# A change to a kernel

A Trainium2 kernel in raw Bass. Each change is traced through the code before it is run; then its result is given, and at the end why.

## The reference

~~~python
import numpy as np
import jax
import jax.numpy as jnp
def _softmax(x, axis=-1):
    return jax.nn.softmax(x, axis=axis)
def _gelu(x):
    return jax.nn.gelu(x, approximate=True)
def _silu(x):
    return jax.nn.silu(x)
def _sigmoid(x):
    return jax.nn.sigmoid(x)
def _layernorm(x, axis=-1, eps=1e-05):
    m = jnp.mean(x, axis=axis, keepdims=True)
    v = jnp.var(x, axis=axis, keepdims=True)
    return (x - m) / jnp.sqrt(v + eps)
def _scatter_add(tgt, idx, src, axis=0):
    return tgt.at[idx].add(src)
def _segment_sum(src, seg, n):
    return jax.ops.segment_sum(src, seg, n)
kernel_name = 'mk_gnn_ffn_d1_gnn_r8_071fa7'
def setup_inputs(seed: int=0):
    np.random.seed(seed)
    _w = jnp.asarray
    def _rec_inputs():
        import jax
        import jax.numpy as jnp
        _gk = jax.random.key(seed)
        x = -0.0003713 + 1 * jax.random.normal(jax.random.fold_in(_gk, 1), (6250, 256), jnp.float32)
        src = jax.random.randint(jax.random.fold_in(_gk, 2), (100000,), 0, 6250, jnp.int32)
        dst = jnp.minimum((6250 * jax.random.uniform(jax.random.fold_in(_gk, 3), (100000,)) ** 2.0).astype(jnp.int32), 49999)
        _o = jnp.argsort(dst, stable=True)
        src = src[_o]
        dst = dst[_o]
        edge_attr_96 = -4.21973e-05 + 0.999841 * jax.random.normal(jax.random.fold_in(_gk, 12), (100000, 96), jnp.float32)
        return (x, src, dst, edge_attr_96)
    x, src, dst, edge_attr_96 = _rec_inputs()
    def _L0_gnn_setup():
        import jax, jax.numpy as jnp
        import numpy as np
        N_NODES = 6250
        N_EDGES = 100000
        EDGE_F = 96
        NODE_F = 256
        GLOB_F = 64
        HIDDEN = 1024
        N_GRAPHS = 8
        MLP_IN = NODE_F + 3 * EDGE_F + GLOB_F
        key = jax.random.key(seed)
        ks = jax.random.split(key, 9)
        x = jax.random.normal(ks[0], (N_NODES, NODE_F), dtype=jnp.float32)
        edge_attr = jax.random.normal(ks[1], (N_EDGES, EDGE_F), dtype=jnp.float32)
        u = jax.random.normal(ks[2], (N_GRAPHS, GLOB_F), dtype=jnp.float32)
        W1 = jax.random.normal(ks[3], (MLP_IN, HIDDEN), dtype=jnp.float32) * (1.0 / np.sqrt(MLP_IN))
        b1 = jax.random.normal(ks[4], (HIDDEN,), dtype=jnp.float32) * 0.01
        W2 = jax.random.normal(ks[5], (HIDDEN, NODE_F), dtype=jnp.float32) * (1.0 / np.sqrt(HIDDEN))
        b2 = jax.random.normal(ks[6], (NODE_F,), dtype=jnp.float32) * 0.01
        edge_index = jax.random.randint(ks[7], (2, N_EDGES), 0, N_NODES, dtype=jnp.int64 if jax.config.jax_enable_x64 else jnp.int32)
        batch = jnp.sort(jax.random.randint(ks[8], (N_NODES,), 0, N_GRAPHS, dtype=jnp.int32))
        return {'x': x, 'edge_attr': edge_attr, 'u': u, 'W1': W1, 'b1': b1, 'W2': W2, 'b2': b2, 'edge_index': edge_index, 'batch': batch}
    _L0_gnn_all = _L0_gnn_setup()
    _L0_gnn_in = {k: v for k, v in _L0_gnn_all.items() if k in ('u', 'W1', 'b1', 'W2', 'b2')}
    del _L0_gnn_all
    def _L0_ffn_setup():
        import jax, jax.numpy as jnp
        import numpy as np
        B, S, H, F, E, K = (8, 512, 256, 512, 16, 2)
        EPS = 1e-05
        key = jax.random.key(seed)
        ks = jax.random.split(key, 9)
        sc = 0.02
        return {'x': jax.random.normal(ks[0], (B, S, H), dtype=jnp.float32), 'gate_w': jax.random.normal(ks[1], (H, E), dtype=jnp.float32) * sc, 'gate_b': jnp.zeros((E,), dtype=jnp.float32), 'w1': jax.random.normal(ks[2], (E, H, F), dtype=jnp.float32) * sc, 'b1': jnp.zeros((E, F), dtype=jnp.float32), 'w2': jax.random.normal(ks[3], (E, F, H), dtype=jnp.float32) * sc, 'b2': jnp.zeros((E, H), dtype=jnp.float32), 'gamma': jnp.ones((H,), dtype=jnp.float32), 'beta': jnp.zeros((H,), dtype=jnp.float32)}
    _L0_ffn_all = _L0_ffn_setup()
    _L0_ffn_in = {k: v for k, v in _L0_ffn_all.items() if k in ('gate_w', 'gate_b', 'w1', 'b1', 'w2', 'b2', 'gamma', 'beta')}
    del _L0_ffn_all
    return {'x': x, 'src': src, 'dst': dst, 'edge_attr_96': edge_attr_96, 'L0_gnn_u': _L0_gnn_in['u'], 'L0_gnn_W1': _L0_gnn_in['W1'], 'L0_gnn_b1': _L0_gnn_in['b1'], 'L0_gnn_W2': _L0_gnn_in['W2'], 'L0_gnn_b2': _L0_gnn_in['b2'], 'L0_ffn_gate_w': _L0_ffn_in['gate_w'], 'L0_ffn_gate_b': _L0_ffn_in['gate_b'], 'L0_ffn_w1': _L0_ffn_in['w1'], 'L0_ffn_b1': _L0_ffn_in['b1'], 'L0_ffn_w2': _L0_ffn_in['w2'], 'L0_ffn_b2': _L0_ffn_in['b2'], 'L0_ffn_gamma': _L0_ffn_in['gamma'], 'L0_ffn_beta': _L0_ffn_in['beta']}
def reference(x, src, dst, edge_attr_96, L0_gnn_u, L0_gnn_W1, L0_gnn_b1, L0_gnn_W2, L0_gnn_b2, L0_ffn_gate_w, L0_ffn_gate_b, L0_ffn_w1, L0_ffn_b1, L0_ffn_w2, L0_ffn_b2, L0_ffn_gamma, L0_ffn_beta):
    import jax
    import jax.numpy as jnp
    def _L0_gnn_ref(x, edge_attr, u, W1, b1, W2, b2, edge_index, batch):
        import jax, jax.numpy as jnp
        import numpy as np
        N_NODES = 6250
        N_EDGES = 100000
        EDGE_F = 96
        NODE_F = 256
        GLOB_F = 64
        HIDDEN = 1024
        N_GRAPHS = 8
        MLP_IN = NODE_F + 3 * EDGE_F + GLOB_F
        col = edge_index[1]
        n = x.shape[0]
        out1 = jax.ops.segment_sum(edge_attr, col, num_segments=n)
        cnt = jax.ops.segment_sum(jnp.ones((edge_attr.shape[0], 1), edge_attr.dtype), col, num_segments=n)
        out2 = jax.ops.segment_max(edge_attr, col, num_segments=n)
        out2 = jnp.where(cnt > 0, out2, jnp.zeros_like(out2))
        out3 = out1 / jnp.maximum(cnt, 1.0)
        h = jnp.concatenate([x, out1, out2, out3, u[batch]], axis=1)
        h = jax.nn.relu(h @ W1 + b1) @ W2 + b2
        return h + x
    def _L0_ffn_ref(x, gate_w, gate_b, w1, b1, w2, b2, gamma, beta):
        import jax, jax.numpy as jnp
        import numpy as np
        B, S, H, F, E, K = (8, 512, 256, 512, 16, 2)
        EPS = 1e-05
        gate_logits = x @ gate_w + gate_b
        topk_vals, topk_idx = jax.lax.top_k(gate_logits, K)
        topk_w = jax.nn.softmax(topk_vals, axis=-1)
        h = jax.nn.relu(jnp.einsum('bsh,ehf->bsef', x, w1) + b1)
        expert_out = jnp.einsum('bsef,efh->bseh', h, w2) + b2
        sel = jnp.take_along_axis(expert_out, topk_idx[:, :, :, None], axis=2)
        moe = jnp.sum(topk_w[..., None] * sel, axis=2)
        y = x + moe
        mu = jnp.mean(y, axis=-1, keepdims=True)
        var = jnp.var(y, axis=-1, keepdims=True)
        return (y - mu) / jnp.sqrt(var + EPS) * gamma + beta
    edge_index = jnp.stack([src, dst])
    batch0 = jnp.zeros((6250,), jnp.int32)
    x = x + _L0_gnn_ref(_layernorm(x, axis=-1), edge_attr_96, L0_gnn_u, L0_gnn_W1, L0_gnn_b1, L0_gnn_W2, L0_gnn_b2, edge_index, batch0)
    x = x + _L0_ffn_ref(_layernorm(x, axis=-1)[None], L0_ffn_gate_w, L0_ffn_gate_b, L0_ffn_w1, L0_ffn_b1, L0_ffn_w2, L0_ffn_b2, L0_ffn_gamma, L0_ffn_beta)[0]
    return x
_drawn_inputs = setup_inputs
def setup_inputs(seed=0):
    import zlib
    import numpy as np
    out = dict(_drawn_inputs(seed))
    spreads = {'L0_ffn_gate_b': (0.0, 0.384),
     'L0_ffn_b1': (0.0, 0.8),
     'L0_ffn_b2': (0.0, 0.367),
     'L0_ffn_gamma': (1.0, 0.2),
     'L0_ffn_beta': (0.0, 0.274)}
    factors = {'L0_gnn_b1': 8.0, 'L0_gnn_b2': 8.0, 'L0_ffn_w1': 3.094}
    for name, (base, spread) in spreads.items():
        noise = np.random.default_rng([zlib.crc32(name.encode()), seed]).standard_normal(out[name].shape)
        drawn = base * np.exp(spread * noise) if base else spread * noise
        out[name] = jnp.asarray(drawn.astype(out[name].dtype))
    for name, factor in factors.items():
        out[name] = (out[name] * factor).astype(out[name].dtype)
    return out
~~~

## The kernel

This version passes the check below. Parts that the changes do not touch are left out, as marked.

~~~python
from contextlib import ExitStack
import concourse.bass as bass
from concourse import mybir
ALU = mybir.AluOpType
ACT = mybir.ActivationFunctionType
AX_X = mybir.AxisListType.X
F32 = mybir.dt.float32
I32 = mybir.dt.int32
U32 = mybir.dt.uint32
P = 128
FMAX = 3.4028234663852886e38
EPS = 1e-5
ROUND = 12582912.0
class Area:
    def __init__(self, mem, lo, hi):
        self.mem, self.at, self.hi = mem, lo, hi
    def take(self, *shape, parts=P, dt=F32):
        n = 1
        for s in shape:
            n *= s
        assert self.at + n <= self.hi, (self.at, n, self.hi)
        ap = self.mem[0:parts, self.at:self.at + n]
        self.at += n + n % 2
        if dt is not F32:
            ap = ap.bitcast(dt)
        if len(shape) > 1:
            names = [f"d{i}" for i in range(len(shape))]
            sizes = {k: v for k, v in zip(names[1:], shape[1:])}
            ap = ap.rearrange(f"p ({' '.join(names)}) -> p {' '.join(names)}", **sizes)
        return ap
class Steps:
    def __init__(self, eng, sem, base=0):
        self.eng, self.sem, self.base, self.n = eng, sem, base, 0
    def mark(self, ins):
        ins.then_inc(self.sem, 1)
        self.n += 1
        return self.n
    def wait(self, n=None):
        self.eng.wait_ge(self.sem, self.base + (self.n if n is None else n))
def in_pairs(eng, n, body, ahead=0, first=0):
    pairs = (n - ahead) // 2
    with eng.Fori(first // 2, pairs) as g:
        body(g * 2, g, 0)
        body(g * 2 + 1, g, 1)
    for i in range(2 * pairs, n):
        body(i, i // 2, i % 2)
def after(i, g, b, n=1):
    return i + n, g + (b + n) // 2, (b + n) % 2
def gnn_moe_kernel(nc, x, dst, edge_attr, u, gW1, gb1, gW2, gb2, gate_w, gate_b,
                   ew1, eb1, ew2, eb2, gamma, beta, out):
    N, D = x.shape
    E, EF = edge_attr.shape
    GF = u.shape[1]
    HID = gW1.shape[1]
    NX, _, FF = ew1.shape
    NT = 125
    TILES = N // NT
    MACROS = TILES // 2
    M = 2 * NT
    DC, HC, FC = D // P, HID // P, FF // P
    T = 80
    PIECES = E // T
    CHUNKS = -(-PIECES // P)
    FULL = CHUNKS - 1
# ... lines 65 to 73 stand in the diff
    LAG = 14
    OB = 5
    EJ = NX * TILES
    HID_U = D + 3 * EF
    LINKS = [(lo, min(lo + 512, CHUNKS * P)) for lo in range(0, CHUNKS * P, 512)]
    assert TILES * NT == N and PIECES * T == E and ROWS * ROWE == E and TILES % SB == 0
# ... lines 80 to 86 stand in the diff
    ys_d = nc.dram_tensor("expert_rows", [SLOT_TILES * P, D], F32).ap()
    def by_macro(t):
        return t.rearrange("(i a p) d -> i p a d", a=2, p=NT)
    def by_tile(t):
        return t.rearrange("(i p) d -> i p d", p=NT)
    dst2 = dst.rearrange("(r c) -> r c", c=ROWE)
    dst_rows = dst.rearrange("(q t) -> q t", t=T)
    edges_q = edge_attr.rearrange("(q t) f -> q t f", t=T)
    sum_q = s_sum.rearrange("(q t) f -> q t f", t=T)
    max_q = s_max.rearrange("(q t) f -> q t f", t=T)
    with ExitStack() as ctx:
# ... lines 98 to 104 stand in the diff
        k = Area(mem, 0, KEPT)
        ident = k.take(P)
# ... lines 107 to 113 stand in the diff
        cbias = k.take(HC)
        b2bc = k.take(2, D, parts=NT)
# ... lines 116 to 121 left out
        node = k.take(TILES, parts=NT)
        firsts, inrow, endn, startn, has, cp, cb, rch, tA, tB = (k.take(TILES, parts=NT) for _ in range(10))
# ... lines 124 to 133 stand in the diff
        gatei = k.take(MACROS, parts=1, dt=I32)
        posU = k.take(2, TILES, parts=NT, dt=U32)
        slotU = k.take(SLOT_TILES, dt=U32)
# ... lines 137 to 155 left out
        Lx = [a.take(2, D, parts=NT) for _ in range(2)]
        Ln = [a.take(2, D, parts=NT) for _ in range(2)]
        Lg = [a.take(2, D, parts=NT) for _ in range(2)]
        Lb = [a.take(2, D, parts=NT) for _ in range(2)]
# ... lines 160 to 171 stand in the diff
        GC = [a.take(2, 2 * EF, parts=NT) for _ in range(2)]
        IXn = [a.take(2, 2, parts=NT, dt=U32) for _ in range(2)]
        CS = [a.take(2, EF, parts=NT) for _ in range(2)]
        diff, take_c, take_p = (a.take(2, EF, parts=NT) for _ in range(3))
        RAW = [a.take(2, 2, EF, parts=NT) for _ in range(2)]
        NB = [a.take(2, 3, EF, parts=NT) for _ in range(2)]
# ... lines 178 to 188 stand in the diff
        a = Area(mem, WORK, WORK_END)
        rowI = a.take(ROWS, parts=1, dt=I32)
        rowF = a.take(ROWS, parts=1)
# ... lines 192 to 202 stand in the diff
        a = Area(mem, KEPT, X2T_AT)
        Oa, Ob, Rk, ioe = (a.take(TILES, NX, parts=NT) for _ in range(4))
# ... lines 205 to 231 left out
        def bank(n, lo=0, hi=512, parts=P):
            return ps[0:parts, n * 512 + lo:n * 512 + hi]
# ... lines 234 to 248 stand in the diff
        st_sum = sem("sum_stored")
        st_max = [sem(f"max_stored{i}") for i in range(2)]
        st_car = [sem(f"carry_stored{i}") for i in range(2)]
        chunk_done = sem("chunk_in_dram")
        gathered = [sem(f"gathered{i}") for i in range(2)]
        diffed, picked = sem("diffed"), sem("picked")
        pick_step = sem("pick_step")
# ... lines 256 to 262 stand in the diff
        x2_st = [sem(f"x2_rows_stored{i}") for i in range(2)]
        x2_rows, x2_stored, x2_turned, x2_out, logits, logits_out, eb2_loaded = sem("x2_rows"), sem("x2_stored"), sem("x2_turned"), sem("x2_turned_out"), sem("logits"), sem("logits_out"), sem("eb2_loaded")
# ... lines 265 to 273 left out
        pos_copied, er_read = sem("pos_copied"), sem("combine_rows_read")
# ... lines 275 to 277 left out
        c_step, c_var, c_sd, c_nm, c_norm, c_last, c_out = (sem(f"combine_{n}") for n in ("step", "var", "sd", "shift", "norm", "last", "out"))
# ... lines 279 to 281 left out
        def hold(eng, sem, value):
            eng.wait_ge(sem, value)
            eng.sem_inc(passed, 1)
# ... lines 285 to 292 left out
        def _(sp):
            sp.dma_start(Dst[:, 0:FULL, :], dst_rows[0:FULL * P, :].rearrange("(s p) t -> p s t", p=P)).then_inc(ld_dst, 16)
            sp.dma_start(Dst[0:LASTP, FULL, :], dst_rows[FULL * P:PIECES, :]).then_inc(ld_dst, 16)
            sp.dma_start(Eb[0][:], edges_q[0:P]).then_inc(e_got[0], 16)
            sp.dma_start(rowI, dst2[:, 0:1].rearrange("r o -> o r"), allow_slow_non_contiguous=True).then_inc(ld_dst, 16)
            sp.dma_start(tailI, dst_rows[:, T - 1:T].rearrange("r o -> o r"), allow_slow_non_contiguous=True).then_inc(ld_dst, 16)
            sp.dma_start(Eb[1][:], edges_q[P:2 * P]).then_inc(e_got[1], 16)
            def edge_chunk(s, g, b):
# ... lines 301 to 310 left out
                sp.sem_inc(chunk_done, 1)
                if not isinstance(s, int) or s + 2 < CHUNKS:
                    more = LASTP if isinstance(s, int) and s + 2 == FULL else P
                    sp.dma_start(Eb[b][0:more], edges_q[bass.ds((s + 2) * P, more)]).then_inc(e_got[b], 16)
# ... lines 315 to 319 left out
                expert_weights(e)
# ... lines 321 to 328 stand in the diff
                sp.dma_start(by_macro(x1b_d)[bass.ds(i, 1)], Lb[b]).then_inc(x1b_stored[b], 16)
                sp.wait_ge(x2_rows, i + 1)
# ... lines 331 to 338 stand in the diff
            sp.wait_ge(x1b_stored[0], (MACROS - MACROS // 2 + 1) * 16)
            sp.wait_ge(x1b_stored[1], (MACROS // 2 + 1) * 16)
            sp.wait_ge(x2_st[0], (MACROS - MACROS // 2 + 1) * 16)
            sp.wait_ge(x2_st[1], (MACROS // 2 + 1) * 16)
            sp.sem_inc(x2_stored, 1)
# ... lines 344 to 353 left out
            sp.sem_inc(ys_all, 1)
# ... lines 355 to 369 left out
        def _(pool):
# ... lines 371 to 385 left out
            pool.affine_select(out=upper, in_=upper, compare_op=ALU.is_gt, fill=0.0, base=0,
                               pattern=[[1, NT]], channel_multiplier=-1)
            pool.affine_select(out=shift, in_=shift, compare_op=ALU.not_equal, fill=1.0, base=1,
# ... lines 389 to 402 stand in the diff
            s1.mark(pool.tensor_scalar(rstd, dev2, 1.0 / D, EPS, ALU.mult, ALU.add))
            s1.wait()
# ... lines 405 to 412 stand in the diff
                pool.tensor_copy(IXn[b], IX[:, bass.ds(2 * i, 2), :]).then_inc(ix_copied, 1)
                pool.wait_ge(ix_copied, i + 1)
                hold(pool, chunk_done, level * LEVEL)
                for lv in range(1, LEVELS + 1):
                    edges, pieces = min(E, lv * LEVEL * P * T), min(PIECES, lv * LEVEL * P)
                    with pool.If(level == lv):
                        for a in range(2):
                            last, before = (bass.IndirectOffsetOnAxis(IXn[b][:, a, n:n + 1], 0) for n in range(2))
# ... lines 421 to 427 stand in the diff
                pool.wait_ge(joined, i + 1)
# ... lines 429 to 432 left out
                pool.tensor_tensor(take_p, GM[b], take_p, ALU.mult).then_inc(picked, 1)
                pool.wait_ge(picked, i + 1)
                pool.tensor_tensor(RAW[b][:, :, 1, :], take_c, take_p, ALU.add).then_inc(joined, 1)
# ... lines 436 to 438 left out
            pool.sem_inc(joined, 1)
# ... lines 440 to 443 left out
            def slot_rows(i, g, b):
# ... lines 445 to 447 left out
                pool.indirect_dma_start(out=XG[b], out_offset=None, in_=x2_d,
                                        in_offset=bass.IndirectOffsetOnAxis(slot_now[b], 0)).then_inc(xg_got[b], 16)
            in_pairs(pool, SLOT_TILES, slot_rows)
            pool.wait_ge(ys_all, 1)
            def expert_rows(i, g, b):
# ... lines 453 to 455 left out
                for m in range(CB):
                    for kk in range(2):
                        pool.indirect_dma_start(out=ER[b][:, kk, m, :], out_offset=None, in_=ys_d,
                                                in_offset=bass.IndirectOffsetOnAxis(pos_now[b][:, kk, m:m + 1], 0)).then_inc(er_got[b], 16)
            in_pairs(pool, TILES // CB, expert_rows)
        @block.scalar
# ... lines 462 to 515 stand in the diff
                    act.activation(CS[b][:, a, :], GC[b][:, a, 0:EF], ACT.Identity, scale=cp[:, bass.ds(2 * i + a, 1)])
                hold(act, diffed, i + 1)
                for a in range(2):
                    act.activation(take_p[:, a, :], diff[:, a, :], ACT.Sign, scale=cp[:, bass.ds(2 * i + a, 1)]).then_inc(pick_step, 1)
# ... lines 520 to 522 left out
                act.activation(take_p, take_c, ACT.Identity, bias=ones[0:NT, 0:1], scale=-1.0).then_inc(carried, 1)
            def mask_rows(i, g, b):
                act.wait_ge(joined, i + 2)
# ... lines 526 to 531 stand in the diff
                act.wait_ge(turned, i + 3)
                act.activation(XT[b], bank(0, 0, DC * M).rearrange("p (c n) -> p c n", c=DC), ACT.Identity)
                act.activation(AT[b][:, 0:2, :], bank(1, 0, 2 * M, EF).rearrange("p (s n) -> p s n", s=2), ACT.Identity)
                act.activation(AT[b][:, 2, :], bank(2, 0, M, EF), ACT.Identity).then_inc(turned_out, 1)
            def relu(i, g, hc):
                act.wait_ge(h_psum, i * HC + hc + 1)
                if hc == 0:
                    act.wait_ge(g_psum, 2 * i + 2)
                act.activation(H[:, hc, :], bank(3 + hc % 2, 0, M), ACT.Relu, bias=cbias[:, hc:hc + 1]).then_inc(h_ready, 1)
            def root(r, b):
                act.wait_ge(var2_ready, r + 1)
                act.activation(sd_now[b], mvt2[b][:, :, 1], ACT.Sqrt, bias=epsc[0:NT]).then_inc(sd2_ready, 1)
            def take_x2(r, b):
                act.wait_ge(x2_turned, r + 3)
                act.wait_ge(logits, r + 1)
                act.activation(x2T[b], bank(7, 0, DC * M).rearrange("p (c n) -> p c n", c=DC), ACT.Identity).then_inc(x2_out, 1)
            def take_logits(r, b):
                act.wait_ge(logits, r + 3)
                act.activation(Lo[:, bass.ds(2 * r, 2), :], bank(7, 0, 2 * NX, NT).rearrange("p (a e) -> p a e", a=2),
                               ACT.Identity).then_inc(logits_out, 1)
            def gnn_step(i, g, b, route_too=True):
                more = not isinstance(i, int) or i + 1 < MACROS
# ... lines 554 to 562 left out
                if route_too:
                    take_logits(r, 0)
# ... lines 565 to 583 stand in the diff
            in_pairs(act, LAG, lambda i, g, b: gnn_step(i, g, b, route_too=False))
# ... lines 585 to 595 left out
            def expert_relu(i, g, b):
# ... lines 597 to 599 left out
                for c in range(FC):
                    ins = act.activation(hT[b][:, c, :], bank(4 + b, c * P, (c + 1) * P), ACT.Relu,
                                         bias=eb1c[:, bass.ds(e, 1), c])
                ins.then_inc(h2_ready, 1)
            in_pairs(act, SLOT_TILES, expert_relu)
            def combine_norm(i, g, b):
                act.wait_ge(c_var, i + 1)
                act.activation(sdc[b], mvc[b][:, :, 1], ACT.Sqrt, bias=epsc[0:NT]).then_inc(c_sd, 1)
                act.wait_ge(c_nm, i + 1)
                act.wait_ge(c_last, i + 1)
# ... lines 610 to 614 left out
        def _(pe):
            for sm, n in ((turned, 2), (turned_out, 1), (h_ready, 2), (g_psum, 2), (g_out, 1), (logits, 2), (x2_out, 1), (logits_out, 1),
                          (hot_used, 2), (x2_turned, 2), (xt_psum, 2), (xt_ready, 2), (h1_ready, 2), (h2_ready, 2), (y_psum, 2), (y_ready, 2)):
                pe.sem_inc(sm, n)
            pe.wait_ge(consts, 1)
            pe.wait_ge(heads_f, 1)
            pe.matmul(bank(0, 0, ROWS, NT), ones[0:1, 0:NT], rowF, start=True, stop=True).then_inc(bc_firsts, 1)
# ... lines 622 to 631 left out
            pe.matmul(bank(5, 1, TILES, NT), corner, endn[:, 0:TILES - 1], start=False, stop=True).then_inc(starts_psum, 1)
# ... lines 633 to 643 left out
            def layer1(i, g, b, between=None):
                pe.wait_ge(turned_out, i + 2)
                for hc in range(HC):
                    pe.wait_ge(h_ready, i * HC + hc + 1)
# ... lines 648 to 655 left out
            def layer2(i, g, b, between=None):
                pe.wait_ge(h_ready, i * HC + HC + 2)
# ... lines 658 to 710 left out
            pe.matmul(slots, zeros[0:NT, 0:P], ones[0:NT, 0:SLOT_TILES], start=False, stop=True).then_inc(slots_psum, 1)
# ... lines 712 to 751 left out
            turn_slots(1, 0, 1)
            expert1(0, 0, 0)
# ... lines 754 to 760 stand in the diff
                dve.sem_inc(sm, 16)
            st = Steps(dve, dve_setup)
# ... lines 763 to 784 left out
            def edges(s, g, b):
                parts = LASTP if isinstance(s, int) and s == FULL else P
                now = bass.ds(s, 1)
                dve.wait_ge(e_got[b], (g + 1) * 16)
                dve.wait_ge(st_sum, (s + 1) * 16)
                for f in range(EF):
                    ins = dve.tensor_tensor_scan(out=Sb[0:parts, :, f], data0=Kk[0:parts, now, :].rearrange("p o t -> p (o t)"), data1=Eb[b][0:parts, :, f],
                                                 initial=0.0, op0=ALU.mult, op1=ALU.add)
                ins.then_inc(sum_scanned, 1)
                for f in range(EF):
                    ins = dve.tensor_tensor_scan(out=Eb[b][0:parts, :, f], data0=Kx[0:parts, now, :].rearrange("p o t -> p (o t)"), data1=Eb[b][0:parts, :, f],
                                                 initial=-FMAX, op0=ALU.min, op1=ALU.max)
                ins.then_inc(max_scanned, 1)
                dve.wait_ge(sum_scanned, s + 1)
                dve.wait_ge(max_scanned, s + 1)
                s1 = Steps(dve, carry_step, s * 22)
                for n, rows in enumerate((Sb, Eb[b])):
                    for q in range(4):
                        s1.mark(dve.transpose(CT[b][32 * n:32 * n + 32, :, 32 * q:32 * q + 32],
                                              rows[32 * q:32 * q + 32, T - 1, :].rearrange("p (b c) -> p b c", b=3)))
                s1.wait()
                for n, (mask, o0, o1) in enumerate(((L[0:32], ALU.mult, ALU.add), (L[32:64], ALU.min, ALU.max))):
                    for r in range(3):
                        s1.mark(dve.tensor_tensor_scan(out=CT[b][32 * n:32 * n + 32, r, :], data0=mask[:, bass.ds(s * P, P)], data1=CT[b][32 * n:32 * n + 32, r, :],
                                                       initial=CT[1 - b][32 * n:32 * n + 32, r, P - 1:P], op0=o0, op1=o1))
                s1.wait()
                for n in range(2):
                    for q in range(4):
                        s1.mark(dve.transpose(CR[b][32 * q:32 * q + 32, n, :].rearrange("p (b c) -> p b c", b=3),
                                              CT[b][32 * n:32 * n + 32, :, 32 * q:32 * q + 32]))
                s1.wait()
                assert s1.n == 22
                dve.sem_inc(carry_ready, 1)
# ... lines 818 to 820 left out
            dve.sem_inc(dve_search, 1)
            with dve.Fori(0, TILES) as j:
                dve.wait_ge(dve_search, j + 1)
                dve.scalar_tensor_tensor(out=junk[:, 0:ROWS], in0=bank(0, 0, ROWS, NT), scalar=node[:, bass.ds(j, 1)],
                                         in1=ones[0:NT, 0:ROWS], op0=ALU.is_le, op1=ALU.mult,
                                         accum_out=firsts[:, bass.ds(j, 1)]).then_inc(dve_search, 1)
            dve.wait_ge(dve_search, TILES + 1)
# ... lines 828 to 841 stand in the diff
            op(dve.tensor_tensor(tA, endn, startn, ALU.subtract))
            op(dve.tensor_scalar(has, tA, 1.0, None, ALU.min))
# ... lines 844 to 862 left out
            dve.sem_inc(index_ready, 1)
# ... lines 864 to 874 stand in the diff
                s1.wait()
                s1.mark(dve.tensor_tensor(Lg[b], Lg[b], Lx[b], ALU.add))
                s1.wait()
# ... lines 878 to 889 stand in the diff
                dve.wait_ge(rs2_ready, i + 1)
# ... lines 891 to 897 left out
                dve.sem_inc(ln_read, 1)
# ... lines 899 to 909 left out
            dve.wait_ge(chunk_done, CHUNKS)
# ... lines 911 to 915 left out
            dve.wait_ge(logits_out, MACROS + 1)
# ... lines 917 to 927 left out
            dve.tensor_tensor(both.rearrange("p e j -> p j e"), Oa, Ob, ALU.add).then_inc(prefix_in, 1)
# ... lines 929 to 958 left out
            for kk in range(2):
                def hi_rows(n, g, b, kk=kk):
                    dve.wait_ge(hot_used, n + 1 + kk * (TILES // OB))
                    dve.tensor_tensor(OL[b], spread(numbers[0:NT], 1, OB), spread(loq[:, kk, bass.ds(n * OB, OB)], 2, P), ALU.is_equal)
                    for m in range(OB):
                        j = bass.ds(n * OB + m, 1)
                        ins = dve.scalar_tensor_tensor(out=OH[b][:, m, :], in0=numbers[0:NT, 0:SLOT_TILES], scalar=hiq[:, kk, j],
# ... lines 966 to 969 left out
            dve.tensor_copy(slotU, bank(0, 0, SLOT_TILES)).then_inc(slots_ready, 1)
# ... lines 971 to 974 left out
            dve.sem_inc(dve_free, 1)
            def take_slots(i, g, b):
                dve.wait_ge(xt_psum, i + 3)
                dve.tensor_copy(XgT[b].rearrange("p c n -> p (c n)"), bank(b, 0, DC * P)).then_inc(xt_ready, 1)
            def take_hidden(i, g, b):
                dve.wait_ge(h1_psum, i + 1)
                dve.tensor_copy(hraw[b], bank(2 + b)).then_inc(h1_ready, 1)
            def take_y(i, g, b):
# ... lines 983 to 985 left out
                dve.tensor_tensor(YO[b], bank(6 + b, 0, D), eb2bc[:, bass.ds(e, 1), :].rearrange("p o d -> p (o d)"), ALU.add).then_inc(y_ready, 1)
# ... lines 987 to 997 left out
            def combine(i, g, b):
# ... lines 999 to 1006 left out
                dve.sem_inc(er_read, 1)
# ... lines 1008 to 1013 left out
                dve.sem_inc(c_var, 1)
# ... lines 1015 to 1019 left out
                dve.sem_inc(c_nm, 1)
                assert s1.n == 4 * CB + 2
            def finish(i, g, b):
                dve.wait_ge(c_norm, i + 1)
                dve.wait_ge(out_stored[b], (g + 1) * 16)
                dve.tensor_tensor(Y4[b], Y3[b], spread(gammabc, 1, CB), ALU.mult).then_inc(c_last, 1)
                dve.wait_ge(c_last, i + 3)
# ... lines 1027 to 1054 left out
~~~

## The check

Each version is built for the chip and then run in the instruction-level simulator with its race detector on. The run must end, and the outputs must be finite and agree with the reference within bounds. A version can fail by a data race, a semaphore race, a deadlock, NaN or inf, wrong values, a read of memory that it has not written, or a refusal by the build. The simulator fills memory that was never written with NaN and refuses most reads of bytes that still belong to an earlier tile. The race detector takes semaphore waits and drains, with what follows from them, as order. Queue order serves between TensorE's matmuls and transposes, except in the row-tile case below; on another engine it does not order a compute instruction's write after an earlier compute instruction's read, whatever the distance. It also counts as data races, when nothing orders them, two engines on one PSUM bank and 32-partition quadrant, reads included; two matmuls from different row tiles of one tiling mode into one bank and quadrant; and two Pool instructions in which different Q7 cores both read or both write the same 16 partitions, the cores being counted from each operand's start partition. A wait on an engine's compute instruction covers its earlier compute instructions. Most reads of SBUF or PSUM bytes last written under another tensor's name are refused, padding included.

## Change 1, to the kernel above

~~~diff
--- before.py
+++ after.py
@@ -65,9 +65,10 @@
     LASTP = PIECES - FULL * P
     LEVEL = 1
     LEVELS = CHUNKS // LEVEL
-    ROWS = 250
+    ROWS = 500
     ROWE = E // ROWS
-    SB = 5
+    SB = TILES // 2
+    XB = 10
     SLOT_TILES = (2 * N - NX) // P + NX
     EW = DC * FF + FC * D
     CB = 5
@@ -80,7 +81,6 @@
     s_sum = nc.dram_tensor("run_sum", [E, EF], F32).ap()
     s_max = nc.dram_tensor("run_max", [E, EF], F32).ap()
     carry = nc.dram_tensor("piece_carry", [PIECES, 2 * EF], F32).ap()
-    xln_d = nc.dram_tensor("x_normed", [N, D], F32).ap()
     gnn_d = nc.dram_tensor("gnn_out", [N, D], F32).ap()
     x2_d = nc.dram_tensor("x2_normed", [N, D], F32).ap()
     x1b_d = nc.dram_tensor("x1_plus_beta", [N, D], F32).ap()
@@ -98,7 +98,7 @@
         def sem(name):
             return ctx.enter_context(nc.semaphore(name))
         TOTAL = 53200
-        KEPT = 5000
+        KEPT = 5160
         mem = ctx.enter_context(nc.sbuf_tensor("mem", [P, TOTAL], F32))
         A1 = KEPT + 3 * T * EF
         ROUTE_END = 18400
@@ -107,7 +107,7 @@
         upper = k.take(NT, parts=NT)
         shift = k.take(NT, parts=NT)
         corner = k.take(NT, parts=NT)
-        ones = k.take(ROWE)
+        ones = k.take(ROWS)
         zeros = k.take(P)
         numbers = k.take(P)
         b1col = k.take(HC)
@@ -124,10 +124,9 @@
         wsel = k.take(2, TILES, parts=NT)
         IX = k.take(TILES, 2, parts=NT, dt=U32)
         rowU = k.take(TILES, parts=NT, dt=U32)
-        row_now = [k.take(1, parts=NT, dt=U32) for _ in range(SB)]
         rstd, nmr, rpow = (k.take(TILES, parts=NT) for _ in range(3))
         stat = [k.take(6, parts=NT) for _ in range(4)]
-        sum_now = [k.take(2, parts=NT) for _ in range(2)]
+        sum_now = [k.take(XB, parts=NT) for _ in range(2)]
         nmean, dev2 = (k.take(TILES, parts=NT) for _ in range(2))
         Lo = k.take(TILES, NX, parts=NT)
         gatef = k.take(MACROS, parts=1)
@@ -160,12 +159,14 @@
         X2T_AT = ROUTE_END - 2 * (DC * M + 2 * D)
         EARLY = (LN2 - ROUTE_END) // EW
         a = Area(mem, A1, TOTAL)
+        W_AT = a.at
         W1x = a.take(DC, HID)
         W1a = a.take(3, HID, parts=EF)
+        W2 = a.take(HC, D)
         W1u = a.take(HID, parts=GF)
         u0 = a.take(1, parts=GF)
-        W2 = a.take(HC, D)
         WORK = a.at
+        XR = [a.take(2, D, parts=NT) for _ in range(2)]
         XN = [a.take(2, D, parts=NT) for _ in range(2)]
         GM = [a.take(2, EF, parts=NT) for _ in range(2)]
         GS = [a.take(2, EF, parts=NT) for _ in range(2)]
@@ -178,11 +179,11 @@
         XT = [a.take(DC, M) for _ in range(2)]
         AT = [a.take(3, M, parts=EF) for _ in range(2)]
         H = a.take(HC, M)
-        GO = [a.take(2, D, parts=NT) for _ in range(2)]
+        GO = a.take(2, D, parts=NT)
         WORK_END = a.at
         Dst = a.take(CHUNKS, T, dt=I32)
         Kk = a.take(CHUNKS, T)
-        Kx = a.take(CHUNKS, T)
+        Kx = Dst.bitcast(F32)
         L = a.take(CHUNKS * P, parts=64)
         CT = [a.take(3, P, parts=64) for _ in range(2)]
         CR = [a.take(2, EF) for _ in range(2)]
@@ -192,11 +193,11 @@
         tailI = a.take(PIECES, parts=1, dt=I32)
         tailF = a.take(PIECES, parts=1)
         Lrow = a.take(CHUNKS * P, parts=1)
-        SR = [a.take(ROWE, parts=NT, dt=I32) for _ in range(SB)]
+        SR = a.take(SB, ROWE, parts=NT, dt=I32)
+        junk = a.take(ROWS, parts=NT)
+        a = Area(mem, W_AT, WORK)
+        XA = [a.take(XB, D, parts=NT) for _ in range(2)]
         dropped = [a.take(D, parts=NT) for _ in range(2)]
-        XA = [a.take(2, D, parts=NT) for _ in range(2)]
-        XO = [a.take(2, D, parts=NT) for _ in range(2)]
-        junk = a.take(ROWE, parts=NT)
         a = Area(mem, X2T_AT, ROUTE_END)
         x2T = [a.take(DC, M) for _ in range(2)]
         X2now = [a.take(2, D, parts=NT) for _ in range(2)]
@@ -234,15 +235,12 @@
         ld_dst, ld_par, consts, consts_step = sem("ld_dst"), sem("ld_par"), sem("consts_ready"), sem("consts_step")
         dve_setup, dve_search, dve_counts = sem("dve_setup"), sem("firsts_counted"), sem("rows_counted")
         bc_firsts, bc_tails, heads_f, tails_f = sem("firsts_spread"), sem("tails_spread"), sem("firsts_float"), sem("tails_float")
-        rows_ready, row_copied, row_read = sem("rows_ready"), sem("row_copied"), sem("row_read")
-        row_got = [sem(f"row_got{i}") for i in range(SB)]
+        rows_ready, row_read = sem("rows_ready"), sem("row_read")
+        row_got = sem("rows_got")
         ends_ready, starts_psum, index_ready = sem("ends_ready"), sem("starts_psum"), sem("index_ready")
         cbias_psum, cbias_ready = sem("cbias_psum"), sem("cbias_ready")
-        xb_got = [sem(f"x_again_got{i}") for i in range(2)]
         stats_step, var_ready, norm1_step, rstd_ready = sem("moments_step"), sem("deviations_ready"), sem("norm1_step"), sem("rstd_ready")
         xa_got = [sem(f"xa_got{i}") for i in range(2)]
-        xo_ready = sem("xo_ready")
-        xo_stored = [sem(f"xo_stored{i}") for i in range(2)]
         setup_done = sem("setup_done")
         e_got = [sem(f"edges_got{i}") for i in range(2)]
         sum_scanned, max_scanned, carry_step, carry_ready = sem("sum_scanned"), sem("max_scanned"), sem("carry_step"), sem("carry_ready")
@@ -256,7 +254,7 @@
         ix_copied, carried, joined, node_rows = sem("ix_copied"), sem("carried"), sem("joined"), sem("node_rows")
         turned, turned_out = sem("turned"), sem("turned_out")
         h_psum, h_ready, g_psum, g_out = sem("h_psum"), sem("h_ready"), sem("g_psum"), sem("g_out")
-        go_stored = [sem(f"gnn_rows_stored{i}") for i in range(2)]
+        go_stored = sem("gnn_rows_stored")
         ln_got = [sem(f"norm2_rows_got{i}") for i in range(2)]
         ln_read, ln_step, x1b_ready = sem("norm2_rows_read"), sem("norm2_step"), sem("x1b_ready")
         x1b_stored = [sem(f"x1b_stored{i}") for i in range(2)]
@@ -321,8 +319,7 @@
             def norm2_rows(i, g, b):
                 sp.wait_ge(ln_read, i + 1)
                 sp.dma_start(Lx[b], by_macro(x)[bass.ds(i, 1)]).then_inc(ln_got[b], 16)
-                sp.dma_start(Ln[b], by_macro(xln_d)[bass.ds(i, 1)]).then_inc(ln_got[b], 16)
-                sp.wait_ge(go_stored[b], (g + 2) * 16)
+                sp.wait_ge(go_stored, (i + 2) * 16)
                 sp.dma_start(Lg[b], by_macro(gnn_d)[bass.ds(i, 1)]).then_inc(ln_got[b], 16)
             def norm2_load_and_store(i, g, b):
                 sp.wait_ge(x1b_ready, i + 1)
@@ -331,8 +328,6 @@
                 sp.dma_start(by_macro(x2_d)[bass.ds(i, 1)], X2now[b]).then_inc(x2_st[b], 16)
                 if not isinstance(i, int) or i + 2 < MACROS:
                     norm2_rows(*after(i, g, b, 2))
-            sp.wait_ge(xo_stored[0], (MACROS - MACROS // 2 + 1) * 16)
-            sp.wait_ge(xo_stored[1], (MACROS // 2 + 1) * 16)
             norm2_rows(0, 0, 0)
             norm2_rows(1, 0, 1)
             in_pairs(sp, MACROS, norm2_load_and_store, ahead=2)
@@ -389,14 +384,6 @@
                                pattern=[[-1, NT]], channel_multiplier=1)
             pool.affine_select(out=corner, in_=corner, compare_op=ALU.not_equal, fill=1.0, base=-(NT - 1),
                                pattern=[[-1000, NT]], channel_multiplier=1).then_inc(consts, 1)
-            pool.wait_ge(rows_ready, 1)
-            with pool.Fori(0, TILES // SB) as g:
-                for b in range(SB):
-                    hold(pool, row_read, g * SB + b + 1)
-                    pool.tensor_copy(row_now[b], rowU[:, bass.ds(g * SB + b, 1)]).then_inc(row_copied, 1)
-                    hold(pool, row_copied, g * SB + b + 1)
-                    pool.indirect_dma_start(out=SR[b], out_offset=None, in_=dst2,
-                                            in_offset=bass.IndirectOffsetOnAxis(row_now[b], 0)).then_inc(row_got[b], 16)
             s1 = Steps(pool, norm1_step)
             pool.wait_ge(var_ready, 1)
             s1.mark(pool.memset(rpow, -0.5))
@@ -405,8 +392,15 @@
             s1.mark(pool.tensor_tensor(rstd, rstd, rpow, ALU.pow))
             s1.wait()
             pool.tensor_tensor(nmr, nmean, rstd, ALU.mult).then_inc(rstd_ready, 1)
+            pool.wait_ge(rows_ready, 1)
+            for half in range(2):
+                if half:
+                    pool.wait_ge(row_read, SB + 1)
+                for m in range(SB):
+                    pool.indirect_dma_start(out=SR[:, m, :], out_offset=None, in_=dst2,
+                                            in_offset=bass.IndirectOffsetOnAxis(rowU[:, half * SB + m:half * SB + m + 1], 0)).then_inc(row_got, 16)
             pool.wait_ge(index_ready, 1)
-            pool.wait_ge(setup_done, 2)
+            pool.wait_ge(setup_done, 1)
             def gather(i, g, b):
                 level = pool.value_load(gatei[0:1, bass.ds(i, 1)], min_val=1, max_val=LEVELS)
                 hold(pool, turned, i + 1)
@@ -421,7 +415,7 @@
                             pool.indirect_dma_start(out=GM[b][:, a, :], out_offset=None, in_=s_max[0:edges], in_offset=last).then_inc(gathered[b], 16)
                             pool.indirect_dma_start(out=GS[b][:, a, :], out_offset=None, in_=s_sum[0:edges], in_offset=last).then_inc(gathered[b], 16)
                             pool.indirect_dma_start(out=GC[b][:, a, :], out_offset=None, in_=carry[0:pieces], in_offset=before).then_inc(gathered[b], 16)
-                pool.dma_start(XN[b], by_macro(xln_d)[bass.ds(i, 1)]).then_inc(gathered[b], 16)
+                pool.dma_start(XR[b], by_macro(x)[bass.ds(i, 1)]).then_inc(gathered[b], 16)
             def join(i, g, b):
                 before = GC[b][:, :, EF:2 * EF]
                 pool.wait_ge(gathered[b], (g + 1) * 7 * 16)
@@ -462,54 +456,37 @@
         def _(act):
             def param(dst_ap, src, slow=False):
                 act.dma_start(dst_ap, src, allow_slow_non_contiguous=slow).then_inc(ld_par, 16)
+            for b in range(2):
+                act.dma_start(XA[b], x.rearrange("(i a p) d -> i p a d", a=XB, p=NT)[b:b + 1]).then_inc(xa_got[b], 16)
             param(W1u, gW1[HID_U:HID_U + GF, :])
             param(u0, u[0:1, :].rearrange("o g -> g o"), slow=True)
             param(b1col, gb1.rearrange("(c p) -> p c", p=P), slow=True)
-            param(W1x, gW1[0:D, :].rearrange("(c p) h -> p c h", p=P))
-            param(W1a, gW1[D:D + 3 * EF, :].rearrange("(s f) h -> f s h", f=EF))
-            param(W2, gW2.rearrange("(c p) d -> p c d", p=P))
             param(b2bc, spread(row(gb2, NT), 1, 2))
             param(betabc, spread(row(beta, NT), 1, 2))
             param(gammabc, row(gamma, NT))
             param(gwt, gate_w.rearrange("(c p) e -> p c e", p=P))
             param(gbbc, row(gate_b, NT))
             param(eb1c, eb1.rearrange("e (c p) -> p e c", p=P), slow=True)
-            for sm in (xo_stored[0], xo_stored[1], go_stored[0], go_stored[1]):
-                act.sem_inc(sm, 16)
-            for b in range(2):
-                act.dma_start(XA[b], by_macro(x)[b:b + 1]).then_inc(xa_got[b], 16)
-            def moments(i, g, b):
-                s1 = Steps(act, stats_step, i * 5)
-                act.wait_ge(xa_got[b], (g + 1) * 16)
-                for a in range(2):
-                    s1.mark(act.activation(dropped[a], XA[b][:, a, :], ACT.Identity, scale=-1.0 / D, accum_out=sum_now[b][:, a:a + 1]))
-                hold(act, stats_step, i * 5 + 2)
-                for a in range(2):
-                    s1.mark(act.activation(dropped[a], XA[b][:, a, :], ACT.Square, bias=sum_now[b][:, a:a + 1], accum_out=dev2[:, bass.ds(2 * i + a, 1)]))
-                s1.mark(act.activation(nmean[:, bass.ds(2 * i, 2)], sum_now[b], ACT.Identity))
+            act.sem_inc(go_stored, 16)
+            def moments(i, b, more):
+                s1 = Steps(act, stats_step, i * (2 * XB + 1))
+                act.wait_ge(xa_got[b], (i // 2 + 1) * 16)
+                for a in range(XB):
+                    s1.mark(act.activation(dropped[a % 2], XA[b][:, a, :], ACT.Identity, scale=-1.0 / D, accum_out=sum_now[b][:, a:a + 1]))
+                    act.wait_ge(stats_step, s1.base + s1.n - (a < XB - 1))
+                for a in range(XB):
+                    s1.mark(act.activation(dropped[a % 2], XA[b][:, a, :], ACT.Square, bias=sum_now[b][:, a:a + 1], accum_out=dev2[:, XB * i + a:XB * i + a + 1]))
+                    act.wait_ge(stats_step, s1.base + s1.n - (a < XB - 1))
+                s1.mark(act.activation(nmean[:, XB * i:XB * i + XB], sum_now[b], ACT.Identity))
                 s1.wait()
-                if not isinstance(i, int) or i + 2 < MACROS:
-                    act.dma_start(XA[b], by_macro(x)[bass.ds(i + 2, 1)]).then_inc(xa_got[b], 16)
-            in_pairs(act, MACROS, moments, ahead=2)
-            act.wait_ge(stats_step, 5 * MACROS)
+                if more:
+                    act.dma_start(XA[b], x.rearrange("(i a p) d -> i p a d", a=XB, p=NT)[i + 2:i + 3]).then_inc(xa_got[b], 16)
+            for i in range(TILES // XB):
+                moments(i, i % 2, i + 2 < TILES // XB)
             act.sem_inc(var_ready, 1)
-            for b in range(2):
-                act.dma_start(XA[b], by_macro(x)[b:b + 1]).then_inc(xb_got[b], 16)
-            act.wait_ge(rstd_ready, 1)
-            def norm1(i, g, b):
-                act.wait_ge(xb_got[b], (g + 1) * 16)
-                act.wait_ge(xo_stored[b], (g + 1) * 16)
-                for a in range(2):
-                    act.activation(XO[b][:, a, :], XA[b][:, a, :], ACT.Identity, bias=nmr[:, bass.ds(2 * i + a, 1)],
-                                   scale=rstd[:, bass.ds(2 * i + a, 1)]).then_inc(xo_ready, 1)
-                act.wait_ge(xo_ready, 2 * i + 2)
-                act.dma_start(by_macro(xln_d)[bass.ds(i, 1)], XO[b]).then_inc(xo_stored[b], 16)
-                if not isinstance(i, int) or i + 2 < MACROS:
-                    act.dma_start(XA[b], by_macro(x)[bass.ds(i + 2, 1)]).then_inc(xb_got[b], 16)
-            in_pairs(act, MACROS, norm1, ahead=2)
-            act.wait_ge(xo_stored[0], (MACROS - MACROS // 2 + 1) * 16)
-            act.wait_ge(xo_stored[1], (MACROS // 2 + 1) * 16)
-            act.sem_inc(setup_done, 1)
+            param(W1x, gW1[0:D, :].rearrange("(c p) h -> p c h", p=P))
+            param(W1a, gW1[D:D + 3 * EF, :].rearrange("(s f) h -> f s h", f=EF))
+            param(W2, gW2.rearrange("(c p) d -> p c d", p=P))
             def carry_in(i, g, b):
                 act.wait_ge(gathered[b], (g + 1) * 7 * 16)
                 for a in range(2):
@@ -526,6 +503,7 @@
                 for a in range(2):
                     j = bass.ds(2 * i + a, 1)
                     act.activation(NB[b][:, a, 0:2, :], RAW[b][:, a, :, :], ACT.Identity, scale=has[:, j])
+                    act.activation(XN[b][:, a, :], XR[b][:, a, :], ACT.Identity, bias=nmr[:, j], scale=rstd[:, j])
                     ins = act.activation(NB[b][:, a, 2, :], RAW[b][:, a, 0, :], ACT.Identity, scale=rch[:, j])
                 ins.then_inc(node_rows, 1)
             def take_turned(i, g, b):
@@ -565,19 +543,20 @@
                     root(r + 2, 0)
                 if more:
                     take_turned(*after(i, g, b))
-                act.wait_ge(go_stored[b], (g + 1) * 16)
+                act.wait_ge(go_stored, (i + 1) * 16)
                 for a in range(2):
                     act.wait_ge(g_psum, 2 * i + a + 3)
-                    ins = act.activation(GO[b][:, a, :], bank(5 + a, 0, D, NT), ACT.Identity)
+                    ins = act.activation(GO[:, a, :], bank(5 + a, 0, D, NT), ACT.Identity)
                     if route_too and a == 0:
                         take_x2(r + 1, 1)
                 ins.then_inc(g_out, 1)
                 act.wait_ge(g_out, i + 2)
-                act.dma_start(by_macro(gnn_d)[bass.ds(i, 1)], GO[b]).then_inc(go_stored[b], 16)
+                act.dma_start(by_macro(gnn_d)[bass.ds(i, 1)], GO).then_inc(go_stored, 16)
                 if route_too:
                     take_logits(r + 1, 1)
                     root(r + 3, 1)
             act.wait_ge(cbias_ready, 1)
+            act.wait_ge(rstd_ready, 1)
             carry_in(0, 0, 0)
             mask_rows(0, 0, 0)
             take_turned(0, 0, 0)
@@ -754,7 +733,7 @@
             in_pairs(pe, SLOT_TILES, expert_step, ahead=2)
         @block.vector
         def _(dve):
-            for sm, n in ((row_read, SB), (ln_read, 2), (er_read, 2), (c_last, 2)):
+            for sm, n in ((row_read, 1), (ln_read, 2), (er_read, 2), (c_last, 2)):
                 dve.sem_inc(sm, n)
             for sm in (x1b_stored[0], x1b_stored[1], yo_stored[0], yo_stored[1], out_stored[0], out_stored[1],
                        x2_st[0], x2_st[1], st_sum):
@@ -828,14 +807,17 @@
             op(dve.tensor_scalar(firsts, firsts, 1.0, 0.0, ALU.subtract, ALU.max))
             dve.tensor_copy(rowU, firsts).then_inc(rows_ready, 1)
             edges(1, 0, 1)
-            with dve.Fori(0, TILES // SB) as g:
-                for b in range(SB):
-                    dve.wait_ge(row_got[b], (g + 1) * 16)
-                    dve.wait_ge(row_read, g * SB + b + SB)
-                    dve.scalar_tensor_tensor(out=junk, in0=SR[b], scalar=node[:, bass.ds(g * SB + b, 1)],
-                                             in1=ones[0:NT], op0=ALU.is_le, op1=ALU.mult,
-                                             accum_out=inrow[:, bass.ds(g * SB + b, 1)]).then_inc(row_read, 1)
-            dve.wait_ge(row_read, TILES + SB)
+            def in_row(half):
+                dve.wait_ge(row_got, (half + 1) * SB * 16)
+                with dve.Fori(0, SB) as m:
+                    dve.wait_ge(row_read, m + half * SB + 1)
+                    dve.scalar_tensor_tensor(out=junk[:, 0:ROWE], in0=SR[:, bass.ds(m, 1), :].rearrange("p o e -> p (o e)"), scalar=node[:, bass.ds(half * SB + m, 1)],
+                                             in1=ones[0:NT, 0:ROWE], op0=ALU.is_le, op1=ALU.mult,
+                                             accum_out=inrow[:, bass.ds(half * SB + m, 1)]).then_inc(row_read, 1)
+            in_row(0)
+            edges(2, 1, 0)
+            in_row(1)
+            dve.wait_ge(row_read, TILES + 1)
             dve.scalar_tensor_tensor(out=endn, in0=firsts, scalar=float(ROWE), in1=inrow, op0=ALU.mult, op1=ALU.add).then_inc(ends_ready, 1)
             dve.wait_ge(starts_psum, 1)
             op(dve.tensor_copy(startn, bank(5, 0, TILES, NT)))
@@ -864,11 +846,16 @@
             dve.wait_ge(cbias_psum, 1)
             dve.tensor_tensor(cbias, bank(4, 0, HC), b1col, ALU.add).then_inc(cbias_ready, 1)
             dve.sem_inc(setup_done, 1)
-            in_pairs(dve, CHUNKS, edges, ahead=2, first=2)
+            edges(3, 1, 1)
+            in_pairs(dve, CHUNKS, edges, ahead=2, first=4)
+            dve.wait_ge(rstd_ready, 1)
             def norm2(i, g, b):
-                s1 = Steps(dve, ln_step, i * 7)
-                dve.wait_ge(ln_got[b], (g + 1) * 48)
+                s1 = Steps(dve, ln_step, i * 9)
+                dve.wait_ge(ln_got[b], (g + 1) * 32)
                 dve.wait_ge(x1b_stored[b], (g + 1) * 16)
+                for a in range(2):
+                    j = bass.ds(2 * i + a, 1)
+                    s1.mark(dve.tensor_scalar(Ln[b][:, a, :], Lx[b][:, a, :], rstd[:, j], nmr[:, j], ALU.mult, ALU.add))
                 s1.mark(dve.tensor_tensor(Lg[b], Lg[b], b2bc, ALU.add))
                 s1.wait()
                 s1.mark(dve.tensor_tensor(Lg[b], Lg[b], Ln[b], ALU.add))
@@ -878,12 +865,12 @@
                 for a in range(2):
                     s1.mark(dve.bn_stats(stat[2 * b + a], Lg[b][:, a, :]))
                 dve.tensor_tensor(Lb[b], Lg[b], betabc, ALU.add).then_inc(x1b_ready, 1)
-                hold(dve, ln_step, i * 7 + s1.n)
+                hold(dve, ln_step, i * 9 + s1.n)
                 for a in range(2):
                     s1.mark(dve.bn_aggr(mvt2[b][:, a, :], stat[2 * b + a]))
                 s1.wait()
                 dve.sem_inc(var2_ready, 1)
-                assert s1.n == 7
+                assert s1.n == 9
             def norm2_write(i, g, b):
                 dve.wait_ge(sd2_ready, i + 1)
                 dve.reciprocal(rs_now[b], sd_now[b]).then_inc(rs2_ready, 1)
~~~

### Trace

**Step 1. The hunks in order.**
- Constants: `ROWS` 250 to 500, so `ROWE` = 200; `SB` = 25; `XB` = 10.
- `xln_d` goes. `KEPT` becomes 5160. `ones` is 500 wide, `row_now` goes, `sum_now` is 10 wide.
- `W2` moves before `W1u`. `XR` is added, `GO` becomes single, and `Kx` becomes `Dst.bitcast(F32)`.
- `SR` is one [25, 200] tile, and `XA` and `dropped` lie over `W_AT`.
- Semaphores: `row_got` and `go_stored` are single; `row_copied`, `xb_got`, `xo_ready` and `xo_stored` go.
- SP: no load of `Ln`, no `xo_stored` waits, `go_stored` at `(i + 2) * 16`.
- Pool: `rstd` first, then two halves of 25 row gathers; `setup_done` at 1; `XR` loaded in `gather`.
- ACT: `moments` in five blocks, the large weights loaded after it, `norm1` removed, `XN` made in `mask_rows`.
- DVE: `in_row` twice, `edges(2)` and `edges(3)` straight-line, `norm2` makes `Ln`.

**Step 2. Space.** The kept area gains 100 for `ones` and 16 for `sum_now`, and loses 10: net 106 against 160 more.

`A1` = 5160 + 23040 = 28200. `W1x`, `W1a`, `W2`, `W1u`, `u0` take 2048 + 3072 + 2048 + 1024 + 2 = 8194, so `WORK` = 36394. The work tiles sum to 11484, giving `WORK_END` = 47878. `Dst`, `Kk`, `L`, `CT`, `CR` add 800 + 800 + 1280 + 768 + 384 = 4032, ending at 51910 of 53200.

The setup area needs 500 + 500 + 1250 + 1250 + 1280 + 5000 + 500 = 10280, below 11484. `XA` and `dropped` take 5120 + 512 = 5632, inside the first 7168 words, so `W1u` and `u0` are not touched. The route area that begins at `KEPT` loses 160 words, and part of its contents is left out.

**Step 3. `moments`.** Can a scratch tile be written twice without order? Trip `i`=0 has base 0. At `a`=0 the count is 1 and the wait is for 0. At `a`=1 it waits for 1, so `a`=2 reuses `dropped[0]` after `a`=0 has finished. At `a`=9 the wait is for 10, hence every `sum_now` column is complete before `Square` reads it. The second loop ends with a wait for 20, the copy to `nmean` is mark 21, and `s1.wait()` covers it. `2 * XB + 1` = 21 agrees with the next base.

Loads: `i`=0, 1, 2 fetch blocks 2, 3, 4; `xa_got[b]` is awaited at 16, 16, 32, 32, 48. Each refill follows `s1.wait()`, so the old reads are over. Block row `a` is tile 10`i`+`a`, which matches the `dev2` column.

**Step 4. Weights over `XA`.** `param(W1x, ...)` overwrites `XA[0]`. The last block ended in `stats_step` ≥ 105, and every `XA` DMA had been awaited. The overwrite is therefore ordered. `ld_par` still receives twelve loads. Its waits are left out; a wait for the full 192 remains reachable, since `moments` needs only the `x` loads.

**Step 5. Startup cycle?** Pool now waits `var_ready` before it serves DVE's rows. ACT reaches `var_ready` with no wait on Pool, DVE or PE. Pool then takes `rows_ready`, which DVE raises before `edges(1)`. The chain has no return edge.

**Step 6. Row gathers.** `row_read` starts at 1. The first half issues 25 DMAs, 400 increments, and DVE waits for 400. `in_row(0)` trip `m` waits for `m`+1: 1, then 13 at `m`=12, then 25 at `m`=24, leaving 26. Pool waits for `SB + 1` = 26 before it overwrites `SR`. The second 25 cannot fill the first wait, because they are issued only after DVE has passed it. The DMA page of the Trainium skill warns of exactly that filling when transfers share a semaphore; here each wait is for every increment issued. The second half waits for 800, runs from 26 to 50, and the final wait is for 51 = `TILES + 1`. Each `junk` write follows the previous one's increment.

`bank(0, 0, ROWS, NT)` is 2000 bytes, within one bank. `endn` uses `ROWE` = 200 consistently with `dst2` of [500, 200].

**Step 7. `edges`.** Static 0 to 3, then `Fori(2, 4)` gives 4 to 7, then 8 and 9: each chunk once. `edges(2, 1, 0)` waits `e_got[0]` ≥ 32 and `st_sum` ≥ 48. SP supplies these from chunks 0 and 1, already issued by DVE; the body of `edge_chunk` is partly left out, but nothing visible in it needs the rows.

**Step 8. `Kx` over `Dst`.** Would a write to `Kx` destroy input still needed? The lines that compute `Kk` and `Kx` are left out. The scan needs only an equal/unequal mask, which can come from `Kk`; no fault is visible, and this stays open.

**Step 9. `XR` and `XN`.** `gather(i)` holds `turned` ≥ `i`+1. With initial 2, macro `m` leaves `turned` at `m`+3, so macro `i`-2 has been turned. That turn follows `node_rows`, put on the last activation of `mask_rows`, after `XN` was written and `XR` read. Thus the `XR` refill is ordered behind its reader.

`mask_rows` for `i` waits `joined` ≥ `i`+2, which follows Pool's wait on `gathered` at (`g`+1)·112. Six indirect loads plus `XR` make seven. The same chain frees `XN[b]`. PE's wait in its turn is left out; if it used only `gathered` for `XN`, the new ACT write would be unordered with the read. `rstd_ready` is awaited on ACT before `carry_in(0, 0, 0)`.

**Step 10. WORK reuse with `setup_done` at 1.** The removed half covered ACT's use of `XA` and `XO` there. ACT now uses none of it during setup, and DVE's increment follows its last uses of `SR` and `junk`.

**Step 11. `GO`.** The counter starts at 16. Trip 0 waits for 16 and its store makes 32; SP waits 32 for macro 0. Trip 24 waits 400. One store is in flight at a time, so neither wait is ambiguous.

**Step 12. `norm2`.** Marks: two scalings, three adds, two `bn_stats`, hold at 7, two `bn_aggr`: 9. The `Ln` writes are marks 1 and 2, and `s1.wait()` at 3 covers them before the add reads `Ln`. `ln_got` receives two loads, 32 per trip. The previous reading of `Ln[b]` was awaited at its own mark. Two fp32 pointer scalars share a dtype, as the VectorE page of the Trainium skill requires. The scaling yields x·rstd − mean·rstd, the removed `xln_d` value. Earlier stores from these bytes lie before SP's `Lx` load, which DVE awaits.

**Step 13. Weighing.** No visible fault was met. Left-out lines carry the remaining doubt: the construction of `Kx`, PE's wait before turning `XN`, and the route area's total. A pass is forecast. The riskiest new access is ACT's write of `XN[b]` in `mask_rows`; its reuse is closed by `hold(pool, turned, i + 1)` through `gathered` and `joined`, and its reading by `ins.then_inc(node_rows, 1)` if PE waits there. Failing that, a data race would be the likeliest failure.

Verdict before the run: it passes the check (chance of passing: 77 in 100).

### Result

The version passed the check.

## Why change 1 passed

A near version gave wrong values:

~~~text
output 0 (6250, 256): relative error 9.945e-01 (under 2e-2 is asked for); farthest at (886, 216): 11.380400657653809 for -8.782411575317383
~~~

From that version to this one:

~~~diff
--- before.py
+++ after.py
@@ -849,8 +849,12 @@
             edges(3, 1, 1)
             in_pairs(dve, CHUNKS, edges, ahead=2, first=4)
+            dve.wait_ge(rstd_ready, 1)
             def norm2(i, g, b):
-                s1 = Steps(dve, ln_step, i * 7)
+                s1 = Steps(dve, ln_step, i * 9)
                 dve.wait_ge(ln_got[b], (g + 1) * 32)
                 dve.wait_ge(x1b_stored[b], (g + 1) * 16)
+                for a in range(2):
+                    j = bass.ds(2 * i + a, 1)
+                    s1.mark(dve.tensor_scalar(Ln[b][:, a, :], Lx[b][:, a, :], rstd[:, j], nmr[:, j], ALU.mult, ALU.add))
                 s1.mark(dve.tensor_tensor(Lg[b], Lg[b], b2bc, ALU.add))
                 s1.wait()
@@ -862,10 +866,10 @@
                     s1.mark(dve.bn_stats(stat[2 * b + a], Lg[b][:, a, :]))
                 dve.tensor_tensor(Lb[b], Lg[b], betabc, ALU.add).then_inc(x1b_ready, 1)
-                hold(dve, ln_step, i * 7 + s1.n)
+                hold(dve, ln_step, i * 9 + s1.n)
                 for a in range(2):
                     s1.mark(dve.bn_aggr(mvt2[b][:, a, :], stat[2 * b + a]))
                 s1.wait()
                 dve.sem_inc(var2_ready, 1)
-                assert s1.n == 7
+                assert s1.n == 9
             def norm2_write(i, g, b):
                 dve.wait_ge(sd2_ready, i + 1)
~~~

It could most easily have broken at `Ln` in `norm2`. SP no longer runs `sp.dma_start(Ln[b], by_macro(xln_d)...)`, yet DVE still adds `Ln[b]` into `Lg[b]`. The replacement writer is `dve.tensor_scalar(Ln[b][:, a, :], Lx[b][:, a, :], rstd[:, j], nmr[:, j], ALU.mult, ALU.add)`, once per half, which gives x·rstd − mean·rstd, the normalised row.

It is ordered on both sides. `ln_got[b]` is awaited at `(g + 1) * 32`, two loads per trip, so `Lx` has landed. `dve.wait_ge(rstd_ready, 1)` covers Pool's statistics. The scalings are marks 1 and 2, the `b2bc` add is mark 3, and the following `s1.wait()` covers all three before `Ln` is read. With two more marks the trip base and the hold become `i * 9`, and the assertion 9.

The near version already waits for 32 but lacks the scalings and the `rstd_ready` wait. Its `i * 7` counts still balance, so it ends, and its message is wrong values, relative error 9.945e-01. `Ln` is a slice of the single tensor `mem`, so the add likely took finite bytes left there by earlier work, with no refusal by tensor name. The rule comes from the code: a removed load needs a new writer before the surviving read. The run on a chip is not run.

The trace in hindsight. The forecast was right. Step 12 decided it: it found the new writer of `Ln`, counted nine marks (two scalings, three adds, two `bn_stats`, two `bn_aggr`), placed the hold at 7 and matched two loads with 32. 

Step 12's remark that earlier stores from these bytes lie before the `Lx` load rests on left-out lines. Steps 8 and 9 left doubts open on unprinted lines, as did step 2 on an unprinted total; the pass settles the doubts of steps 8 and 9 for the simulator only, and step 2's total through the assertion in `take`. Step 13 ranked the write of `XN[b]` as riskiest; the near run shows that omitting the `Ln` write fails, and step 12 had closed that one.

To carry over. When a change removes the DMA that filled a tile still read later, find the instruction that now writes that tile, the waits on its inputs, and the mark that covers it before the read. Balanced semaphore counts alone do not show that the tile was written.
